# A change to a kernel

A Trainium2 kernel in raw Bass. Each change is traced through the code before it is run; then its result is given, and at the end why.

## The inputs

The reference program's inputs, by name, type and shape:

~~~text
L0_attn_x: float32 [4, 1024, 1024]
L0_attn_wq_w: float32 [1024, 1024]
L0_attn_wq_b: float32 [1024]
L0_attn_wk_w: float32 [1024, 256]
L0_attn_wk_b: float32 [256]
L0_attn_wv_w: float32 [1024, 256]
L0_attn_wv_b: float32 [256]
L0_attn_wo_w: float32 [1024, 1024]
L0_attn_wo_b: float32 [1024]
L0_ffn_router_w: float32 [4, 1024]
L0_ffn_A: float32 [4, 16, 1024]
L0_ffn_B: float32 [4, 1024, 16]
L0_c: float32 [4, 1024]
L0_wmod: float32 [1024, 6144]
~~~

## The kernel

This version passes the check below. Parts that the changes do not touch are left out, as marked.

~~~python
import math
from contextlib import ExitStack
from dataclasses import dataclass
from typing import Any
import concourse.bass as bass
from concourse import mybir
ALU = mybir.AluOpType
ACT = mybir.ActivationFunctionType
F32 = mybir.dt.float32
F32R = mybir.dt.float32r
BF16 = mybir.dt.bfloat16
AX_X = mybir.AxisListType.X
P = 128
EPS = 1e-5
GATE_FLOOR = 0.25
def is_int(i, value):
    return isinstance(i, int) and i == value
@dataclass
class Ahead:
# ... lines 20 to 28 left out
    s_ready: Any
    max_done: Any
    m_turned: Any
    m_ready: Any
    m_hi_done: Any
    m_back_done: Any
    m_lo_done: Any
# ... lines 36 to 42 stand in the diff
        sp.dma_start(rows[:, b, :, :], m_rows[32 * b:32 * b + 32, :].bitcast(F32)).then_inc(landed, 16)
@dataclass
class Meet:
    a_f: Any
    a_hi: Any
    a_lo: Any
    x_sb: Any
# ... lines 50 to 60 stand in the diff
    a_ready: Any
def adaln_block(nc, x, w_q, w_k, w_v, w_o, b_q, b_k, b_v, b_o, lora_in, lora_out, c_t, w_mod, ident_in, earlier_in, out):
    NTOK, D = x.shape
    NB = c_t.shape[2]
    S = NTOK // NB
    KT = D // P
    NKV = w_k.shape[1]
    HD = 32
    REP = D // NKV
    G = NKV // HD
    E = 4
    R = lora_out.shape[0] // E
    BLK = 512
# ... lines 74 to 76 left out
    NIT = NB * G
# ... lines 78 to 82 left out
    att_d = nc.dram_tensor("att_d", (NIT, P, S), F32, kind="Internal").ap()
    mod_raw_d = nc.dram_tensor("mod_raw_d", (4, NB, D), F32, kind="Internal").ap()
    mod_gate_d = nc.dram_tensor("mod_gate_d", (4, NB, D), F32, kind="Internal").ap()
    with ExitStack() as whole:
        def keep(name, shape, dt):
            return whole.enter_context(nc.sbuf_tensor(name, shape, dt))
        def sem(name):
            return whole.enter_context(nc.semaphore(name))
        ident = keep("ident", [P, P], F32)
        q_at = -(-nc.sbuf_base // 32) * 32
        q_st = keep("q_st", [3 * HD + 2, 4, 2, S], F32R)
        k_at = q_at + 8 * S * 4
# ... lines 95 to 103 left out
        s_ps = whole.enter_context(nc.psum_tensor("s_ps", [P, 2, S], F32))
        ahead = Ahead(q_st, k_st, mx, m_parts, m_t, m_rows, s_ps, [sem(f"q_in{u}") for u in range(4)],
# ... lines 106 to 110 left out
        wo_hi = keep("wo_hi", [P, KT, D], F32R)
        wo_at = nc.sbuf_base
        wo_lo = keep("wo_lo", [P, KT, D], F32R)
        assert nc.sbuf_base == wo_at + KT * D * 4
        wo_f = nc.alloc_sbuf_tensor_at("wo_f", [P, KT, D], F32, offset=wo_at)
        p_at = nc.sbuf_base
        back_ps = whole.enter_context(nc.psum_tensor("back_ps", [P, 4, 512], F32))
        def at(name, shape, dt, offset):
            return nc.alloc_sbuf_tensor_at(name, shape, dt, offset=offset)
        meet = Meet(at("a_f", [P, 2, KT, P], F32, q_at),
# ... lines 121 to 134 stand in the diff
            def _(sp):
                attention[0](sp)
                ending[0](sp)
            @block.gpsimd
            def _(pool):
                attention[1](pool)
                ending[1](pool)
# ... lines 142 to 153 left out
def project(nc, x, w_q, w_k, w_v, b_q, b_k, b_v, c_t, w_mod, ident_in, ident,
            q_hi_d, q_lo_d, k_hi_d, k_lo_d, v_d, mod_raw_d, mod_gate_d, ahead, q_at, k_at, m_at):
    NTOK, D = x.shape
    NB = c_t.shape[2]
    KT = D // P
    NKV = w_k.shape[1]
    KVT = NKV // P
    HD = 32
    G = NKV // HD
    NW = D + 2 * NKV
    BLK = 512
    HALF = 256
# ... lines 166 to 180 left out
    PREPARE_FIRST = {-1: [("fetch", 0)], 3: [("stats", 0)], 4: [("norm", 0)],
                     5: [("turn", 0, 0), ("turn", 0, 1), ("turn", 0, 2)],
                     6: [("turn", 0, 3), ("turn", 0, 4), ("turn", 0, 5)],
                     7: [("turn", 0, 6), ("turn", 0, 7), ("fetch", 1)], 8: [("stats", 1)], 9: [("norm", 1)],
                     10: [("turn", 1, 0), ("turn", 1, 1), ("turn", 1, 2)],
# ... lines 186 to 193 stand in the diff
        if kt == KT // 2:
            FIRST += [("shift", 1)]
        FIRST += [("w", kt), ("turn", 0, kt), ("turn", 1, kt)]
        if kt >= 1:
            FIRST += [("first", kt - 1)]
        if kt < KT // 2:
            FIRST += [("modulate", 1, 2 * kt), ("modulate", 1, 2 * kt + 1)]
    FIRST += [("first", KT - 1)]
    RING = [("mod", 0, kt) for kt in range(KT)]
# ... lines 203 to 207 left out
    def loaded(item):
        at = RING.index(item)
# ... lines 210 to 214 left out
    def events(prepare, modulate, first=False, last=False):
# ... lines 216 to 234 left out
    with ExitStack() as ctx:
        def sb(name, shape, dt):
            return ctx.enter_context(nc.sbuf_tensor(name, shape, dt))
        def sem(name):
            return ctx.enter_context(nc.semaphore(name))
        def at(name, shape, dt, offset):
            return nc.alloc_sbuf_tensor_at(name, shape, dt, offset=offset)
# ... lines 242 to 292 left out
        o_ready = sem("o_ready")
# ... lines 294 to 304 left out
        with nc.Block() as block:
            @block.sync
            def _(sp):
                def fetch(half):
                    if not is_int(half, 0):
                        sp.wait_ge(turned, half * KT)
# ... lines 311 to 313 left out
                sp.dma_start(ident[:, :], ident_in).then_inc(small_in, 16)
                sp.dma_start(bias_qk[:, 0:QG], b_q).then_inc(small_in, 16)
                sp.dma_start(bias_qk[:, QG:QK], b_k).then_inc(small_in, 16)
                sp.dma_start(bias_v[:, :], b_v.partition_broadcast(P)).then_inc(small_in, 16)
                def load(item):
                    at = RING.index(item)
# ... lines 320 to 328 left out
                    if item[0] == "mod":
                        half, kt = item[1:]
# ... lines 331 to 348 left out
                def do(i, b, par, evs, vec):
                    cols = slice(par * BLK, (par + 1) * BLK)
                    for ev in evs:
# ... lines 352 to 358 left out
                        elif ev[0] == "group" and ev[1] < QK:
# ... lines 360 to 368 left out
                            sp.dma_start(dst_hi[rows, cols], o_hi[:, g % 2, :].bitcast(F32)).then_inc(qk_out[g % 2], 16)
                            sp.wait_ge(o_lo_done, i * QK + (g + 1))
                            sp.dma_start(dst_lo[rows, cols], o_lo[:, g % 2, :].bitcast(F32)).then_inc(qk_out[g % 2], 16)
# ... lines 372 to 377 left out
                        elif ev[0] == "pairs":
                            for s in range(2):
                                sp.wait_ge(qk_out[s], 2 * (32 * QK // 2))
                            sp.wait_ge(o_ready, i * NG)
# ... lines 382 to 411 left out
            def _(act):
                act.wait_ge(small_in, 80)
                nc.scalar.activation(ce[:, :, :], cs[:, :, :], ACT.Exp, scale=-1.0).then_inc(c_exp, 1)
                def weights(ch):
                    slot, kt = slot_of(("w", ch)), ch % KT
                    act.wait_ge(stage_in[slot], loaded(("w", ch)))
                    cols = slice(0, D) if ch < KT else slice(D, NW)
                    nc.scalar.copy(w_hi[:, kt, cols], stage[:, slot, 0:cols.stop - cols.start])\
                      .then_inc(w_hi_done, 1)
                def do(i, b, par, evs, vec):
                    for ev in evs:
                        if ev[0] == "stats":
                            half = i * 2 + (2 + ev[1])
                            act.wait_ge(stats_done, half + 1)
# ... lines 426 to 438 left out
                        elif ev[0] == "turn":
                            hf, kt = ev[1:]
                            tile = tile_at(i, hf, kt)
                            if kt == 0 and hf == 0 and not is_int(i, -1):
                                act.wait_ge(o_ready, i * NG)
# ... lines 444 to 454 left out
            def _(pool):
                def weights(ch):
                    slot, kt = slot_of(("w", ch)), ch % KT
                    pool.wait_ge(w_hi_done, ch + 1)
                    nc.gpsimd.tensor_tensor(w_lo[:, kt, D:NW], stage[:, slot, 0:NW - D],
                                            w_hi[:, kt, D:NW].bitcast(F32),
                                            ALU.subtract).then_inc(wkv_lo_done, 1)
                def do(i, b, par, evs, vec):
                    for ev in evs:
                        if ev[0] == "turn":
                            hf, kt = ev[1:]
                            tile = tile_at(i, hf, kt)
                            cols = slice(hf * HALF, (hf + 1) * HALF)
# ... lines 468 to 482 left out
            def _(dve):
# ... lines 484 to 489 left out
                nc.vector.tensor_tensor(cr[:, :, :], cs[:, :, :], ce[:, :, :], ALU.mult).then_inc(c_step, 1)
# ... lines 491 to 493 left out
                def do(i, b, par, evs, vec):
                    for ev in evs:
                        if ev[0] == "stats":
                            half = i * 2 + (2 + ev[1])
                            xs = normed(i, ev[1])
                            if not is_int(i, -1):
                                dve.wait_ge(x_in, half * 16)
# ... lines 501 to 506 left out
                            dve.wait_ge(ln_step, half * 2 + 1)
# ... lines 508 to 511 left out
                        elif ev[0] == "norm":
                            half = i * 2 + (2 + ev[1])
                            dve.wait_ge(std_done, half + 1)
                            nc.vector.reciprocal(rstd[:, :], std[:, :]).then_inc(ln_step, 1)
                            dve.wait_ge(ln_step, half * 2 + 2)
# ... lines 517 to 540 left out
                        elif ev[0] == "turn":
# ... lines 542 to 547 left out
                            at = b + par
                            nc.vector.tensor_scalar(h_f[:, bank, :], t_ps[:, bank, 0:HALF],
                                                    scale1[:, kt, bass.ds(at, 1)], shift[:, kt, bass.ds(at, 1)],
                                                    ALU.mult, ALU.add).then_inc(h_ready, 1)
                        elif ev[0] == "group":
                            g = ev[1]
                            dve.wait_ge(o_ready, i * NG + (g + 1))
# ... lines 555 to 597 left out
            def _(pe):
# ... lines 599 to 608 left out
                def first_groups(kt):
                    pe.wait_ge(h_lo_done, 2 * kt + 2)
                    pe.wait_ge(wq_lo_done, kt + 1)
                    for g in range(OBANKS):
# ... lines 613 to 615 left out
                        if kt == KT - 1:
                            last.then_inc(o_ready, 1)
                def do(i, b, par, evs, vec):
                    for ev in evs:
                        if ev[0] == "turn":
                            hf, kt = ev[1:]
                            half = i * 2 + (2 + hf)
                            tile = tile_at(i, hf, kt)
                            pe.wait_ge(xn_ready, half + 1)
# ... lines 625 to 663 left out
                        elif ev[0] == "group":
# ... lines 665 to 671 left out
                            for kt in range(KT):
                                for n, (h, w) in enumerate(((h_hi, w_hi), (h_hi, w_lo), (h_lo, w_hi))):
                                    begin, end = kt == 0 and n == 0, kt == KT - 1 and n == 2
# ... lines 675 to 682 left out
                            last.then_inc(o_ready, 1)
                        elif ev[0] == "mod":
                            part = ev[1]
                            if part == 0 and not (is_int(vec, 0)):
                                pe.wait_ge(row_ready, vec)
                            for s in range(SLOTS):
                                pe.wait_ge(stage_in[s], vec * 32 + (stage_base[s] + 16 * (part + 1)))
                                for j in range(4):
                                    last = nc.tensor.matmul(m_ps[32 * j:32 * j + 32, 0:HALF],
                                                            c_rep[:, part * SLOTS + s, :],
                                                            stage[:, s, j * HALF:(j + 1) * HALF],
                                                            start=(part == 0 and s == 0),
                                                            stop=(part == 1 and s == SLOTS - 1))
                                last.then_inc(stage_used, 1)
# ... lines 697 to 703 stand in the diff
    REP = P // HD
    KT = w_o.shape[0] // P
    D = w_o.shape[1]
    SCALE = float(HD) ** -0.5
    QW = 512
    NQW = S // QW
    HEADS = REP // NQW
    NPAIR = NIT * REP // HEADS
    NKT = S // P
    STEPS = NKT
# ... lines 714 to 717 left out
    NS = HEADS * NKT
# ... lines 719 to 721 left out
    TWO = 3
    TWO_STEPS = (5, 6, 7)
    SUM_STEP = 7
# ... lines 725 to 740 stand in the diff
        if is_int(pair, 0):
            at = sum(START_STEPS[:s])
            part = START_PLAN[at:at + START_STEPS[s]]
        else:
            part = STEADY_PLAN[2 * s:2 * s + 2]
        return [(pair + by, (slot + by) % QR, e) for by, e in part
                if not isinstance(pair, int) or pair + by < NPAIR]
    def sb(name, shape, dt):
        return ctx.enter_context(nc.sbuf_tensor(name, shape, dt))
    def sem(name):
        return ctx.enter_context(nc.semaphore(name))
    q_st, k_st, mx, s_ps = ahead.q_st, ahead.k_st, ahead.mx, ahead.s_ps
    m_parts, m_t, m_rows = ahead.m_parts, ahead.m_t, ahead.m_rows
    m_back_done, m_ready = ahead.m_back_done, ahead.m_ready
    p_t = sb("p_t", [P, NKT, REP, QW], F32)
    p_sum = sb("p_sum", [P, 2, REP, QW], F32)
    num_sb = sb("num_sb", [P, 2, QW], F32)
    den_t = sb("den_t", [P, QW // 32, 32], F32)
# ... lines 759 to 764 stand in the diff
    st_ps, num_ps, den_ps = back_ps[:, 0:2, :], back_ps[:, 2, :], back_ps[:, 3, :]
    q_in, k_in, s_ready, max_done = ahead.q_in, ahead.k_in, ahead.s_ready, ahead.max_done
    m_turned, m_hi_done, m_lo_done, m_in = ahead.m_turned, ahead.m_hi_done, ahead.m_lo_done, ahead.m_in
# ... lines 768 to 774 left out
    num_done = sem("num_done")
    sum_done = sem("sum_done")
    sum_used = sem("sum_used")
    two_done = sem("two_done")
# ... lines 779 to 786 left out
    def pairs(eng, do):
        for pair in range(QR):
# ... lines 789 to 792 left out
        for pair in range(NPAIR - QR, NPAIR):
# ... lines 794 to 796 left out
    def sync(sp):
# ... lines 798 to 812 left out
        def store(pair, par):
            sp.wait_ge(a_ready, pair + 1)
            for h in range(NQW):
                sp.dma_start(att_d.rearrange("i p s -> (i p) s")[bass.ds(pair * (HEADS * HD), HEADS * HD),
                                                                 h * QW:(h + 1) * QW],
                             a_sb[h * HEADS * HD:(h + 1) * HEADS * HD, par, :]).then_inc(a_out[par], 16)
        def load_a(T):
            src = att_d.rearrange("i p s -> (i p) s")[0:KT * P, T * P:(T + 1) * P]
            sp.dma_start(meet.a_f[:, T % 2, :, :], src.rearrange("(k p) s -> p k s", p=P)).then_inc(meet.a_in[T % 2], 16)
# ... lines 822 to 825 left out
        def do(pair, slot, it, group):
# ... lines 827 to 833 left out
            if slot % 2 == 1 and not is_int(it, NIT - 1):
                if not below(pair, 2):
                    sp.wait_ge(num_done, (pair - 1) * STEPS)
                load_v(it + 1, 1 - u)
            if is_int(pair, 0):
                sp.dma_start(wo_f[:, :, :], w_o.rearrange("(k p) n -> p k n", p=P)).then_inc(wo_in, 16)
            if is_int(pair, NPAIR - 3):
                for par in range(2):
                    sp.wait_ge(a_out[par], 16 * NQW * NPAIR // 8)
# ... lines 843 to 858 stand in the diff
                for T in range(4):
                    sp.dma_start(meet.x_sb[:, T, :], x[T * P:(T + 1) * P, :]).then_inc(meet.x_in[T], 16)
# ... lines 861 to 868 stand in the diff
        for u in range(2):
            sp.wait_ge(a_out[u], 16 * NQW * NPAIR // 2)
    def gpsimd(pool):
        nc.gpsimd.memset(ones[:, :], 1.0).then_inc(consts, 1)
        def join(pair, par):
            pool.wait_ge(sum_done, pair * SUMS + SUMS)
            pool.wait_ge(two_done, pair * REP + REP)
# ... lines 876 to 879 left out
        def do(pair, slot, it, group):
# ... lines 881 to 883 left out
            for n, kt in enumerate(ADDED[1:]):
                if is_int(pair, NPAIR - 1) and kt in LATE:
                    continue
                pool.wait_ge(exp_done, pair * TILES + (kt * REP + REP))
# ... lines 888 to 897 left out
        def divide(pair, par):
            pool.wait_ge(rden_step, pair * 2 + 2)
            pool.wait_ge(num_taken, pair + 1)
            if not below(pair, 2):
# ... lines 902 to 908 stand in the diff
            if is_int(n, 0):
                act.wait_ge(wo_in, 16)
            nc.scalar.copy(columns(wo_hi, n), columns(wo_f, n)).then_inc(wo_hi_done, 1)
        def tile_hi(T):
            act.wait_ge(meet.a_in[T], 16)
            nc.scalar.copy(meet.a_hi[T][:, :, :], meet.a_f[:, T, :, :]).then_inc(meet.a_hi_done, 1)
        def max_hi(pair, slot):
            act.wait_ge(max_done, pair * NS + NS)
            act.wait_ge(m_turned, pair)
            nc.scalar.copy(m_parts[:, 0:NS], mx[:, 2 * (slot % 2), :]).then_inc(m_hi_done, 1)
# ... lines 919 to 925 left out
        def take_num(pair, par):
            act.wait_ge(num_done, pair * STEPS + STEPS)
# ... lines 928 to 930 left out
        def do(pair, slot, it, group):
            for s in range(STEPS):
                if not below(pair, 1):
                    act.wait_ge(num_done, (pair - 1) * STEPS + (s + 1))
                    if s in ADDED:
                        act.wait_ge(sum_done, (pair - 1) * SUMS + max(ADDED.index(s), 1))
                    else:
# ... lines 938 to 944 stand in the diff
                for c in range(REP):
                    act.wait_ge(st_ready, pair * TILES + (s * REP + c + 1))
                    nc.scalar.activation(p_t[:, s, c, :], st_ps[:, c % 2, :], ACT.Exp, scale=SCALE)\
# ... lines 948 to 956 left out
    def vector(dve):
        def maximum(pair, slot, e):
            if e == 0 and not below(pair, 2):
                dve.wait_ge(m_turned, pair - 1)
            dve.wait_ge(s_ready, pair * NS + (e + 1))
# ... lines 962 to 971 left out
        def add_two(pair, c):
            dve.wait_ge(exp_done, pair * TILES + ((TWO + 1) * REP + c + 1))
            if c == 0 and not below(pair, 1):
                dve.wait_ge(joined, pair * 16)
            nc.vector.tensor_reduce(two_sum[:, c, :], p_t[:, TWO:TWO + 2, c, :].rearrange("p s q -> p q s"),
                                    AX_X, ALU.add).then_inc(two_done, 1)
# ... lines 978 to 997 left out
        def tile_lo(T):
            dve.wait_ge(meet.a_hi_done, T + 1)
            nc.vector.tensor_tensor(meet.a_lo[T][:, :, :], meet.a_f[:, T, :, :], meet.a_hi[T][:, :, :].bitcast(F32),
                                    ALU.subtract).then_inc(meet.a_lo_done, 1)
        def do(pair, slot, it, group):
            for s in range(STEPS):
# ... lines 1004 to 1016 left out
                if s == NEGATE_STEP and not is_int(pair, NPAIR - 1):
                    turn_max(pair + 1)
                for item in maxima[2:]:
# ... lines 1020 to 1026 stand in the diff
        pairs(dve, do)
        add_two(NPAIR - 1, REP - 1)
        for pair in (NPAIR - 2, NPAIR - 1):
            for piece in range(3):
                divide(pair, piece)
    def tensor(pe):
        pe.wait_ge(consts, 1)
        def entry(pair, slot, e, n):
# ... lines 1035 to 1038 left out
            if n == 0 and not (is_int(pair, 0) and e < 2):
                pe.wait_ge(max_done, pair * NS + (e - 1))
            jj, t = e // NKT, e % NKT
            part = nc.tensor.matmul(s_ps[:, e % 2, n * QW:(n + 1) * QW],
# ... lines 1043 to 1045 left out
            if n == NQW - 1:
                part.then_inc(s_ready, 1)
        def scores(pair, slot, s, c):
            h, jj = c // HEADS, c % HEADS
            if not (below(pair, 1) and s == 0 and c < 2):
                pe.wait_ge(exp_done, pair * TILES + (s * REP + c - 1))
# ... lines 1052 to 1056 left out
        def add_num(pair, slot, s):
            pe.wait_ge(exp_done, pair * TILES + (s * REP + REP))
# ... lines 1059 to 1066 left out
            last.then_inc(num_done, 1)
        def add_sum(pair, par):
            last = is_int(pair, NPAIR - 1)
            if last:
                pe.wait_ge(sum_done, pair * SUMS + SUMS - len(LATE))
                pe.wait_ge(den_taken, NPAIR - 1)
# ... lines 1073 to 1080 left out
        def add_two(pair):
            pe.wait_ge(two_done, pair * REP + REP)
            for c in range(REP):
                nc.tensor.matmul(den_ps[c * HD:(c + 1) * HD, :], ones[:, :], two_sum[:, c, :],
                                 start=False, stop=False)
            for kt in LATE:
                for c in range(REP):
                    done = nc.tensor.matmul(den_ps[c * HD:(c + 1) * HD, :], ones[:, :], p_t[:, kt, c, :],
                                            start=False, stop=kt == LATE[-1])
# ... lines 1090 to 1108 stand in the diff
                if not (below(pair, 1) and s == 0):
                    add_num(*before)
                if s == SUM_STEP and not below(pair, 1):
                    add_sum(pair - 1, (slot - 1) % 2)
                scores(pair, slot, s, 2)
                scores(pair, slot, s, 3)
# ... lines 1115 to 1128 stand in the diff
                    entry(*item, n)
        for c in range(2):
            scores(0, 0, 0, c)
        pairs(pe, do)
        add_num(NPAIR - 1, QR - 1, STEPS - 1)
# ... lines 1134 to 1149 stand in the diff
    XR = 4
    def at(name, shape, dt, offset):
        return nc.alloc_sbuf_tensor_at(name, shape, dt, offset=offset)
    small_at = [q_at + 7 * D * 4]
    def small(name, shape, dt):
        begin = small_at[0]
        small_at[0] = begin + -(-4 * math.prod(shape[1:]) // 32) * 32
        assert small_at[0] <= q_at + 8 * D * 4
        return at(name, shape, dt, begin)
# ... lines 1159 to 1173 stand in the diff
    eps = small("eps2", [P, 1], F32)
    stats = small("stats2", [P, 2, 6], F32)
    mv = small("mv2", [P, 2], F32)
    std = small("std2", [P, 1], F32)
    rstd = small("rstd2", [P, 1], F32)
    mid = small("mid", [P, ER + E], F32)
# ... lines 1180 to 1190 left out
    gmid_t = small("gmid_t", [2 * ER, 2, P], F32R)
    o_ps = s_ps
    t_ps = back_ps[:, 0:2, :].rearrange("p u n -> p (u n)")
    g_ps = back_ps[:, 2, :]
    d_ps = back_ps[:, 3, :]
    MID_T = slice(P, 2 * P)
# ... lines 1197 to 1206 stand in the diff
    a_hi_done = meet.a_hi_done
    a_lo_done = meet.a_lo_done
    o_ready = meet.o_ready
# ... lines 1210 to 1245 left out
        return table[:, bass.ds(b, 1), :].rearrange("p b n -> p (b n)")
    def sync(sp):
        for u in range(XR):
# ... lines 1249 to 1265 stand in the diff
                T, b, t = now
                u = t % 2
                sp.wait_ge(a_lo_done, T - 1)
                src = att_d.rearrange("i p s -> (i p) s")[bass.ds(b * (G * P), G * P), t * P:(t + 1) * P]
# ... lines 1270 to 1287 left out
    def gpsimd(pool):
        def do(slot, b, t):
            now = tile_of(slot, b, t, 0)
            if now and not (isinstance(now[0], int) and now[0] < 2):
                T, b, t = now
                u = t % 2
                pool.wait_ge(a_hi_done, T + 1)
# ... lines 1295 to 1316 stand in the diff
            now = tile_of(slot, b, t, 0)
            if now and not (isinstance(now[0], int) and now[0] < 2):
                T, _, tt = now
                u = tt % 2
                act.wait_ge(a_in[u], (T - u) * 8 + 16)
                act.wait_ge(o_ready, T * 2 - 2)
                nc.scalar.copy(a_hi[u][:, :, :], a_f[:, u, :, :]).then_inc(a_hi_done, 1)
# ... lines 1324 to 1334 left out
            if now:
                T, bb, tt = now
                act.wait_ge(mod_ready, 1)
                if is_int(T, 0):
                    act.wait_ge(meet.a_ready, att_d.shape[0] * 2)
# ... lines 1340 to 1346 left out
            if now:
# ... lines 1348 to 1352 left out
                nc.scalar.copy(gmid_f[ER:2 * ER, :], g_ps[ER:2 * ER, MID_T]).then_inc(gmid_taken, 1)
        slots(act, do)
    def vector(dve):
        nc.vector.memset(eps[:, :], EPS).then_inc(consts, 1)
        dve.wait_ge(bo_in, 16)
        dve.wait_ge(mod_turned, 1)
# ... lines 1359 to 1361 left out
        dve.wait_ge(ga_in[0], 16)
        def do(slot, b, t):
            now = tile_of(slot, b, t, 2)
            if now:
                T, bb, tt = now
                xs = x1[:, tt % XR, :]
                if is_int(T, TPB // 2):
                    dve.wait_ge(ga_in[1], 16 * (NB - 1))
                if not (isinstance(T, int) and T < XR):
                    dve.wait_ge(y_out[tt % XR], (T - tt % XR) * (16 // XR) + 16)
                dve.wait_ge(o_ready, T * 2 + 2)
                nc.vector.tensor_tensor(xs, o_ps[:, tt % 2, :], bo[:, :], ALU.add).then_inc(o_taken, 1)
                dve.wait_ge(o_taken, T + 1)
                nc.vector.tensor_tensor(xs, xs, batch(ga, bb), ALU.mult).then_inc(ln_step, 1)
# ... lines 1376 to 1396 left out
            if last_one:
                T, _, tt = last_one
                dve.wait_ge(gmid_taken, T + 1)
                nc.vector.tensor_tensor(gmid_t[ER:2 * ER, tt % 2, :], gmid_f[ER:2 * ER, :],
                                        gmid_t[ER:2 * ER, tt % 2, :].bitcast(F32), ALU.subtract)\
                  .then_inc(gmid_lo_done, 1)
            mids = tile_of(slot, b, t, 3)
            if mids:
# ... lines 1405 to 1411 stand in the diff
                    dve.wait_ge(r_step, T * STEPS + at[0])
                STEPS = 9
                dve.wait_ge(mid_ready, T + 1)
                step(nc.vector.tensor_copy(mid[:, :], g_ps[:, 0:ER + E]))
                logit = mid[:, ER:ER + E]
                rows = logit.unsqueeze(2).broadcast_to([P, E, E])
                cols = logit.unsqueeze(1).broadcast_to([P, E, E])
# ... lines 1419 to 1421 left out
                nc.vector.tensor_scalar(low[:, :], logit, top[:, 0:1], None, ALU.subtract).then_inc(low_ready, 1)
# ... lines 1423 to 1442 left out
        def add(now, half):
            T, _, tt = now
            cols = slice(half * HW, (half + 1) * HW)
            dve.wait_ge(d_ready, T * 2 + (half + 1))
# ... lines 1447 to 1450 left out
    def tensor(pe):
        def project_half(now, half, ks):
            T, _, tt = now
            cols = slice(half * HW, (half + 1) * HW)
            u = tt % 2
            if half == 0 and ks[0] == 0:
                pe.wait_ge(a_lo_done, T + 1)
# ... lines 1458 to 1463 left out
            if ks[-1] == KT - 1:
                last.then_inc(o_ready, 1)
        def experts_half(now, half):
            T, bb, tt = now
            if half == 0:
                if is_int(T, 0):
                    pe.wait_ge(up_step, 5)
                if is_int(tt, TPB - 1) and isinstance(T, int):
                    pe.wait_ge(up_step, 3 * NB + 2)
                pe.wait_ge(gmid_lo_done, T + 1)
            if not (is_int(T, 0) and half == 0):
                pe.wait_ge(y_ready, T * 2 + half)
# ... lines 1476 to 1481 left out
        def do(slot, b, t):
            proj, turn, mids, add = (tile_of(slot, b, t, lag) for lag in (1, 2, 3, 4))
            if proj and is_int(proj[0], 0):
                proj = None
                pe.wait_ge(mod_in, 32)
                for v in range(2):
                    last = nc.tensor.transpose(t_ps[:, v * P:v * P + NB * KT], mod_rows[:, v, :],
                                               ident[0:NB * KT, 0:NB * KT])
                last.then_inc(mod_turned, 1)
            if proj:
                project_half(proj, 0, range(KT))
# ... lines 1493 to 1499 stand in the diff
                for k in range(KT):
                    last = nc.tensor.matmul(g_ps[:, 0:ER + E], h_t[:, tt % 2, k, :], down[:, k, 0:ER + E],
                                            start=k == 0, stop=k == KT - 1)
# ... lines 1503 to 1529 left out
def kernel(L0_attn_x, L0_attn_wq_w, L0_attn_wq_b, L0_attn_wk_w, L0_attn_wk_b, L0_attn_wv_w, L0_attn_wv_b,
# ... lines 1531 to 1540 left out
    down = np.zeros((d, P), np.float32)
# ... lines 1542 to 1551 left out
        "lora_in": tiles(down),
# ... lines 1553 to 1565 left out
~~~

## The check

Each version is built for the chip and then run in the instruction-level simulator with its race detector on. The run must end, and the outputs must be finite and agree with the reference within bounds. A version can fail by a data race, a semaphore race, a deadlock, NaN or inf, wrong values, a read of memory that it has not written, or a refusal by the build. The simulator fills memory that was never written with NaN and refuses most reads of bytes that still belong to an earlier tile.

## Change 1, to the kernel above

~~~diff
--- before.py
+++ after.py
@@ -36,7 +36,7 @@
     m_in: Any
     qk_out: Any
     v_out: Any
-AHEAD = 22
+AHEAD = 24
 def put_row(sp, q_st, slot, m_rows, landed):
     rows = q_st[96:98, slot, :, :].bitcast(F32).rearrange("h j (t b r) -> h b (j t) r", b=4, r=32)
     for b in range(4):
@@ -50,11 +50,19 @@
     bo: Any
     ga: Any
     mod_rows: Any
+    down: Any
+    up_w: Any
+    up_f: Any
+    up_hi: Any
     a_in: Any
     x_in: Any
     bo_in: Any
     ga_in: Any
     mod_in: Any
+    down_in: Any
+    up_w_in: Any
+    up_in: Any
+    up_step: Any
     a_hi_done: Any
     a_lo_done: Any
     o_ready: Any
@@ -121,14 +129,17 @@
                     [at(f"a_hi{u}", [P, KT, P], F32R, q_at + (2 + 2 * u) * S * 4) for u in range(2)],
                     [at(f"a_lo{u}", [P, KT, P], F32R, q_at + (3 + 2 * u) * S * 4) for u in range(2)],
                     at("x_sb", [P, 4, D], F32, p_at),
-                    at("bo", [P, D], F32, p_at + 4 * D * 4), at("ga", [P, NB, D], F32, p_at + 5 * D * 4),
-                    at("mod_rows", [NB * KT, 2, P], F32, k_at),
+                    at("bo", [P, D], F32, p_at + 4 * D * 4), at("ga", [P, NB, D], F32, p_at + 7 * D * 4),
+                    at("mod_rows", [NB * KT, 2, P], F32, p_at + 22 * D * 4), at("down", [P, KT, P], F32, p_at + 5 * D * 4),
+                    at("up_w", [P, D], F32, p_at + 6 * D * 4), at("up_f", [P, D], F32, p_at + 11 * D * 4),
+                    at("up_hi", [P, NB, D], F32R, k_at),
                     [sem(f"a_in{u}") for u in range(2)], [sem(f"x_in{u}") for u in range(4)], sem("bo_in"),
-                    [sem(f"ga_in{u}") for u in range(2)], sem("mod_in"), sem("a_hi_done"), sem("a_lo_done"),
+                    [sem(f"ga_in{u}") for u in range(2)], sem("mod_in"), sem("down_in"), sem("up_w_in"),
+                    [sem(f"up_in{u}") for u in range(2)], sem("up_step"), sem("a_hi_done"), sem("a_lo_done"),
                     sem("o2_ready"), sem("a_ready"))
-        attention = attend(nc, whole, x, w_o, b_o, mod_raw_d, mod_gate_d, ident, wo_hi, wo_lo, wo_f,
+        attention = attend(nc, whole, x, w_o, b_o, lora_in, lora_out, mod_raw_d, mod_gate_d, ident, wo_hi, wo_lo, wo_f,
                            q_hi_d, q_lo_d, k_hi_d, k_lo_d, v_d, att_d, ahead, two_sum, back_ps, meet, p_at)
-        ending = finish(nc, whole, x, lora_in, lora_out, earlier_in, ident, wo_hi, wo_lo, att_d,
+        ending = finish(nc, whole, x, earlier_in, ident, wo_hi, wo_lo, att_d,
                         mod_gate_d, out, s_ps, back_ps, meet, q_at, k_at, p_at)
         with nc.Block() as block:
             @block.sync
@@ -186,8 +197,9 @@
                      11: [("turn", 1, 3), ("turn", 1, 4), ("turn", 1, 5)],
                      12: [("turn", 1, 6), ("turn", 1, 7)]}
     MODULATE_FIRST = {6: [("rows", 0)], 8: [("mod", 0), ("rows", 1)], 11: [("mod", 1)]}
-    BESIDE_LAST = {-1: [("pairs",)], 12: [("negate",)], 13: [("scores", AHEAD - 2), ("scores", AHEAD - 1)]}
-    BESIDE_LAST.update({2 + n // 2: [("scores", n - n % 2), ("scores", n - n % 2 + 1)] for n in range(AHEAD - 2)})
+    BESIDE_LAST = {2 + n // 2: [("scores", n - n % 2), ("scores", n - n % 2 + 1)] for n in range(AHEAD)}
+    BESIDE_LAST[-1] = [("pairs",)]
+    BESIDE_LAST[12] = [("negate",)] + BESIDE_LAST[12]
     LATE = {1 + n // 2: [("w", KT + n - n % 2), ("w", KT + n - n % 2 + 1)] for n in range(KT)}
     FIRST = [("stats", 0), ("norm", 0), ("stats", 1), ("norm", 1), ("modulate", 0), ("shift", 0)]
     for kt in range(KT):
@@ -697,7 +709,7 @@
                 stage_base = [loaded(RING[-SLOTS + slot]) for slot in range(SLOTS)]
                 do(-1, -1, 1, FIRST, None)
                 blocks(pe, do)
-def attend(nc, ctx, x, w_o, b_o, mod_raw_d, mod_gate_d, ident, wo_hi, wo_lo, wo_f,
+def attend(nc, ctx, x, w_o, b_o, lora_in, lora_out, mod_raw_d, mod_gate_d, ident, wo_hi, wo_lo, wo_f,
            q_hi_d, q_lo_d, k_hi_d, k_lo_d, v_d, att_d, ahead, two_sum, back_ps, meet, p_at):
     NIT, _, S = q_hi_d.shape
     HD = 32
@@ -725,16 +737,21 @@
     DIVIDE_STEPS = (1, 2, 3)
     DIVIDE_AFTER = 2
     NEGATE_STEP = 4
+    LORA_SCALE = 4.0
+    FIRST_STEP = STEPS - 3
+    FIRST = [4, 4, 4, 5, 5, 5, 5, 4, 4, 4, 4]
+    assert sum(FIRST) == 3 * KT * NQW
     PIECES = KT * NQW
     SPLIT_SLOT = 1
     HIGH_STEP = 2
     LOW_STEP = 4
     assert PIECES == NPAIR // QR and D == NQW * QW
     assert KT == NKT and NS == 16 and sorted(ADDED + (TWO, TWO + 1)) == list(range(NKT))
-    START_PLAN = [(1, e) for e in range(AHEAD - NS, NS)] + [(2, e) for e in range(NS // 2)]
+    LEAD = 10
+    START_PLAN = [(1, e) for e in range(AHEAD - NS, NS)] + [(2, e) for e in range(LEAD)]
     START_STEPS = [3, 3, 2, 2, 2, 2, 2, 2]
     assert sum(START_STEPS) == len(START_PLAN)
-    STEADY_PLAN = [(1, e) for e in range(NS // 2, NS)] + [(2, e) for e in range(NS // 2)]
+    STEADY_PLAN = [(1, e) for e in range(LEAD, NS)] + [(2, e) for e in range(LEAD)]
     def below(i, value):
         return isinstance(i, int) and i < value
     def beside(pair, slot, s):
@@ -759,6 +776,7 @@
     rden = sb("rden", [P, QW], F32)
     assert nc.sbuf_base == p_at + 4 * (NKT + 2) * REP * QW + 4 * 4 * QW
     v_sb = sb("v_sb", [P, 2, NKT, HD], F32)
+    assert nc.sbuf_base == p_at + 4 * 22 * D + 4 * 2 * NKT * HD
     ones = sb("ones", [P, HD], F32)
     rden_c = sb("rden_c", [P, QW // 32], F32)
     a_sb = sb("a_sb", [P, 2, QW], F32)
@@ -843,16 +861,21 @@
                 for T in range(2):
                     load_a(T)
             if is_int(pair, NPAIR - 2):
+                sp.wait_ge(num_done, pair * STEPS)
                 for v in range(2):
                     sp.dma_start(meet.mod_rows[:, v, :], mod_raw_d[1 + v].rearrange("b (k p) -> (b k) p", p=P))\
                       .then_inc(meet.mod_in, 16)
+                sp.dma_start(meet.up_hi[:, 0, :].bitcast(F32), mod_gate_d[3, 0, :].partition_broadcast(P))\
+                  .then_inc(meet.up_in[0], 16)
             if not (below(pair, 2) or is_int(pair, NPAIR - 1)):
                 store(pair - 2, slot % 2)
             if not is_int(pair, NPAIR - 1):
                 put_max(pair + 1, (slot + 1) % QR)
             else:
+                sp.wait_ge(meet.a_lo_done, 1)
                 for T in range(2, 4):
-                    sp.wait_ge(meet.a_lo_done, T - 1)
+                    if T == 3:
+                        sp.wait_ge(meet.a_lo_done, 2)
                     load_a(T)
                 sp.wait_ge(sum_done, pair * SUMS + 1)
                 sp.wait_ge(num_done, pair * STEPS + 2)
@@ -861,8 +884,14 @@
                 sp.wait_ge(sum_done, pair * SUMS + 2)
                 sp.wait_ge(num_done, pair * STEPS + 3)
                 sp.dma_start(meet.bo[:, :], b_o[0, :].partition_broadcast(P)).then_inc(meet.bo_in, 16)
-                sp.dma_start(meet.ga[:, 0, :], mod_gate_d[0, 0, :].partition_broadcast(P)).then_inc(meet.ga_in[0], 16)
+                sp.dma_start(meet.down[:, :, :], lora_in).then_inc(meet.down_in, 16)
                 store(pair - 2, slot % 2)
+                sp.wait_ge(two_done, NPAIR * REP)
+                sp.wait_ge(num_done, pair * STEPS + 5)
+                for n in range(2):
+                    sp.dma_start(meet.up_w[n * P // 2:(n + 1) * P // 2, :], lora_out).then_inc(meet.up_w_in, 16)
+                for b in range(2):
+                    sp.dma_start(meet.ga[:, b, :], mod_gate_d[0, b, :].partition_broadcast(P)).then_inc(meet.ga_in[b], 16)
         pairs(sp, do)
         store(NPAIR - 2, NPAIR % 2)
         store(NPAIR - 1, (NPAIR - 1) % 2)
@@ -902,7 +931,16 @@
                 pool.wait_ge(a_out[par], (pair - par) * (8 * NQW))
             nc.gpsimd.tensor_tensor(a_sb[:, par, :], rden[:, :], num_sb[:, par, :], ALU.mult).then_inc(a_ready, 1)
         pairs(pool, do)
+        pool.wait_ge(meet.up_w_in, 32)
+        nc.gpsimd.tensor_scalar(meet.up_w[:, :], meet.up_w[:, :], LORA_SCALE, None, ALU.mult).then_inc(meet.up_step, 1)
         divide(NPAIR - 2, NPAIR % 2)
+        pool.wait_ge(meet.up_step, 1)
+        pool.wait_ge(meet.up_in[0], 16)
+        pool.wait_ge(num_done, (NPAIR - 1) * STEPS + 6)
+        nc.gpsimd.tensor_tensor(meet.up_f[:, :], meet.up_hi[:, 0, :].bitcast(F32), meet.up_w[:, :], ALU.mult)\
+          .then_inc(meet.up_step, 1)
+        pool.wait_ge(meet.up_step, 2)
+        nc.gpsimd.tensor_copy(meet.up_hi[:, 0, :], meet.up_f[:, :]).then_inc(meet.up_step, 1)
         divide(NPAIR - 1, (NPAIR - 1) % 2)
     def scalar(act):
         def split(n):
@@ -938,7 +976,7 @@
                         act.wait_ge(two_done, (pair - 1) * REP + REP)
                 if slot == SPLIT_SLOT and s == HIGH_STEP:
                     split(group)
-                if is_int(pair, NPAIR - 2) and s == 2:
+                if is_int(pair, NPAIR - 2) and s == 1:
                     tile_hi(0)
                 if is_int(pair, NPAIR - 1) and s == 2:
                     tile_hi(1)
@@ -1020,7 +1058,7 @@
                     maximum(*item)
                 if slot == SPLIT_SLOT and s == LOW_STEP:
                     split(group)
-                if is_int(pair, NPAIR - 2) and s == LOW_STEP:
+                if is_int(pair, NPAIR - 2) and s == FIRST_STEP - 2:
                     tile_lo(0)
                 if is_int(pair, NPAIR - 1) and s == LOW_STEP:
                     tile_lo(1)
@@ -1090,19 +1128,20 @@
             done.then_inc(two_used, 1)
         def after(pair, slot, s):
             return (pair, slot, s + 1) if s < STEPS - 1 else (pair + 1, (slot + 1) % QR, 0)
-        def first_tile(part):
-            if part == 0:
+        def first_tile(begin, end):
+            if begin == 0:
                 pe.wait_ge(max_done, NPAIR * NS)
                 pe.wait_ge(wo_lo_done, PIECES)
                 pe.wait_ge(meet.a_lo_done, 1)
-            half, first = part // 4, 2 * (part % 4)
-            cols = slice(half * QW, (half + 1) * QW)
-            for k in (first, first + 1):
-                for n, (t, w) in enumerate(((meet.a_hi[0], wo_hi), (meet.a_hi[0], wo_lo), (meet.a_lo[0], wo_hi))):
-                    last = nc.tensor.matmul(s_ps[:, 0, cols], t[:, k, :], w[:, k, cols],
-                                            start=(k == 0 and n == 0), stop=(k == KT - 1 and n == 2))
-            if k == KT - 1:
-                last.then_inc(meet.o_ready, 1)
+            terms = ((meet.a_hi[0], wo_hi), (meet.a_hi[0], wo_lo), (meet.a_lo[0], wo_hi))
+            for m in range(begin, end):
+                half, k, n = m // (3 * KT), m // 3 % KT, m % 3
+                cols = slice(half * QW, (half + 1) * QW)
+                t, w = terms[n]
+                last = nc.tensor.matmul(s_ps[:, 0, cols], t[:, k, :], w[:, k, cols],
+                                        start=(k == 0 and n == 0), stop=(k == KT - 1 and n == 2))
+                if k == KT - 1 and n == 2:
+                    last.then_inc(meet.o_ready, 1)
         def do(pair, slot, it, group):
             for s in range(STEPS):
                 before = (pair, slot, s - 1) if s else (pair - 1, (slot - 1) % QR, STEPS - 1)
@@ -1115,14 +1154,19 @@
                 halves = [(item, n) for item in beside(pair, slot, s) for n in range(NQW)]
                 coming = after(pair, slot, s)
                 last = is_int(pair, NPAIR - 1) and s == STEPS - 1
+                ahead_of = 0
+                if is_int(pair, NPAIR - 1) or (is_int(pair, NPAIR - 2) and s >= FIRST_STEP):
+                    part = (pair - (NPAIR - 2)) * STEPS + s - FIRST_STEP
+                    begin, ahead_of = sum(FIRST[:part]), FIRST[part]
+                    first_tile(begin, begin + ahead_of // 2)
                 for item, n in halves[:3]:
                     entry(*item, n)
                 if not last:
                     scores(*coming, 0)
                 for item, n in halves[3:4]:
                     entry(*item, n)
-                if is_int(pair, NPAIR - 1):
-                    first_tile(s)
+                if ahead_of:
+                    first_tile(begin + ahead_of // 2, begin + ahead_of)
                 if not last:
                     scores(*coming, 1)
                 for item, n in halves[4:]:
@@ -1134,16 +1178,15 @@
         add_sum(NPAIR - 1, (NPAIR - 1) % 2)
         add_two(NPAIR - 1)
     return sync, gpsimd, scalar, vector, tensor
-def finish(nc, ctx, x, lora_in, lora_out, earlier_in, ident, wo_hi, wo_lo, att_d, mod_gate_d, out,
+def finish(nc, ctx, x, earlier_in, ident, wo_hi, wo_lo, att_d, mod_gate_d, out,
            s_ps, back_ps, meet, q_at, k_at, p_at):
     NTOK, D = x.shape
     KT = D // P
     NB = mod_gate_d.shape[1]
     G = att_d.shape[0] // NB
     E = 4
-    ER = lora_out.shape[0]
+    ER = meet.up_w.shape[0] // 2
     R = ER // E
-    LORA_SCALE = 4.0
     NT = NTOK // P
     TPB = NT // NB
     HW = 512
@@ -1159,15 +1202,11 @@
     def sem(name):
         return ctx.enter_context(nc.semaphore(name))
     a_f, a_hi, a_lo, x_sb, bo, ga = meet.a_f, meet.a_hi, meet.a_lo, meet.x_sb, meet.bo, meet.ga
-    mod_rows = meet.mod_rows
-    up_w = at("up_w", [2 * ER, D], F32, p_at + 9 * D * 4)
-    up_f = at("up_f", [2 * ER, D], F32, p_at + 10 * D * 4)
-    up_lo = at("up_lo", [2 * ER, NB, D], F32R, p_at + 11 * D * 4)
-    down = at("down", [P, KT, P], F32, p_at + 15 * D * 4)
+    mod_rows, down, up_w, up_f, up_hi = meet.mod_rows, meet.down, meet.up_w, meet.up_f, meet.up_hi
+    up_lo = at("up_lo", [2 * ER, NB, D], F32R, p_at + 12 * D * 4)
     x1 = at("x1", [P, XR, D], F32, p_at + 16 * D * 4)
     h_t = at("h_t", [P, 2, KT, P], F32, p_at + 20 * D * 4)
     xn = at("xn2", [P, D], F32, q_at + 6 * D * 4)
-    up_hi = at("up_hi", [2 * ER, NB, D], F32R, k_at)
     shift2 = small("shift2", [P, NB, KT], F32)
     scale2 = small("scale2", [P, NB, KT], F32)
     earlier = small("earlier", [P, E, E], F32)
@@ -1197,10 +1236,9 @@
     bo_in = meet.bo_in
     mod_in = meet.mod_in
     ga_in = meet.ga_in
-    lora_loaded = sem("lora_loaded")
-    LORA_LOADS = 16 * (4 + NB)
+    down_in, up_in, up_step = meet.down_in, meet.up_in, meet.up_step
+    earlier_loaded = sem("earlier_loaded")
     mod_ready = sem("mod_ready")
-    up_step = sem("up_step")
     consts = sem("consts2")
     mod_turned = sem("mod_turned")
     a_in, x_in = meet.a_in, meet.x_in
@@ -1249,17 +1287,12 @@
             sp.sem_inc(y_out[u], 16)
         def tables(slot):
             if slot == 1:
+                sp.dma_start(earlier[:, :, :], earlier_in).then_inc(earlier_loaded, 16)
                 for b in range(1, NB):
+                    sp.dma_start(up_hi[:, b, :].bitcast(F32), mod_gate_d[3, b, :].partition_broadcast(2 * ER))\
+                      .then_inc(up_in[1], 16)
+                for b in range(2, NB):
                     sp.dma_start(ga[:, b, :], mod_gate_d[0, b, :].partition_broadcast(P)).then_inc(ga_in[1], 16)
-            if slot == 2:
-                sp.wait_ge(mod_turned, 1)
-                sp.dma_start(down[:, :, :], lora_in).then_inc(lora_loaded, 16)
-                sp.dma_start(earlier[:, :, :], earlier_in).then_inc(lora_loaded, 16)
-                for n in range(2):
-                    sp.dma_start(up_w[n * ER:(n + 1) * ER, :], lora_out).then_inc(lora_loaded, 16)
-                for b in range(NB):
-                    sp.dma_start(up_hi[:, b, :].bitcast(F32), mod_gate_d[3, b, :].partition_broadcast(2 * ER))\
-                      .then_inc(lora_loaded, 16)
         def do(slot, b, t):
             now = tile_of(slot, b, t, 0)
             if now and not (isinstance(now[0], int) and now[0] < 4):
@@ -1295,22 +1328,24 @@
                 nc.gpsimd.tensor_tensor(a_lo[u][:, :, :], a_f[:, u, :, :], a_hi[u][:, :, :].bitcast(F32),
                                         ALU.subtract).then_inc(a_lo_done, 1)
             if is_int(slot, 2):
-                pool.wait_ge(lora_loaded, LORA_LOADS)
-                nc.gpsimd.tensor_scalar(up_w[:, :], up_w[:, :], LORA_SCALE, None, ALU.mult)\
-                  .then_inc(up_step, 1)
-                pool.wait_ge(up_step, 1)
+                pool.wait_ge(a_lo_done, 3)
                 nc.gpsimd.memset(up_lo[ER:2 * ER, :, :].bitcast(F32), 0.0).then_inc(up_step, 1)
-                pool.wait_ge(up_step, 2)
-            if isinstance(slot, int) and 2 <= slot < 2 + NB:
+                pool.wait_ge(up_step, 4)
+                up_low(0)
+            if isinstance(slot, int) and 3 <= slot < 2 + NB:
                 bb = slot - 2
+                if bb == 1:
+                    pool.wait_ge(up_in[1], 16 * (NB - 1))
                 nc.gpsimd.tensor_tensor(up_f[:, :], up_hi[:, bb, :].bitcast(F32), up_w[:, :], ALU.mult)\
                   .then_inc(up_step, 1)
                 pool.wait_ge(up_step, 3 * bb + 3)
                 nc.gpsimd.tensor_copy(up_hi[:, bb, :], up_f[:, :]).then_inc(up_step, 1)
                 pool.wait_ge(up_step, 3 * bb + 4)
-                nc.gpsimd.tensor_tensor(up_lo[0:ER, bb, :], up_f[0:ER, :], up_hi[0:ER, bb, :].bitcast(F32),
-                                        ALU.subtract).then_inc(up_step, 1)
-                pool.wait_ge(up_step, 3 * bb + 5)
+                up_low(bb)
+        def up_low(bb):
+            nc.gpsimd.tensor_tensor(up_lo[0:ER, bb, :], up_f[0:ER, :], up_hi[0:ER, bb, :].bitcast(F32),
+                                    ALU.subtract).then_inc(up_step, 1)
+            pool.wait_ge(up_step, 3 * bb + 5)
         slots(pool, do)
     def scalar(act):
         def do(slot, b, t):
@@ -1405,7 +1440,7 @@
                 T = mids[0]
                 at = [0]
                 if is_int(T, 0):
-                    dve.wait_ge(lora_loaded, LORA_LOADS)
+                    dve.wait_ge(earlier_loaded, 16)
                 def step(ins):
                     at[0] += 1
                     ins.then_inc(r_step, 1)
@@ -1493,7 +1528,7 @@
             if mids:
                 T, _, tt = mids
                 if is_int(T, 0):
-                    pe.wait_ge(lora_loaded, LORA_LOADS)
+                    pe.wait_ge(down_in, 16)
                 pe.wait_ge(h_ready, T + 1)
                 if not is_int(T, 0):
                     pe.wait_ge(gmid_taken, T)
~~~

### Trace

1. The hunks in order:
   - `AHEAD` goes 22 to 24.
   - `Meet` gains `down, up_w, up_f, up_hi, down_in, up_w_in, up_in, up_step`, and `ga` and `mod_rows` move.
   - `BESIDE_LAST` is rebuilt.
   - `attend` takes the lora inputs. `FIRST_STEP`, `FIRST` and `LEAD` are new, and both plans change.
   - Sync gets new loads in pairs 62 and 63.
   - Pool gets scale, multiply and copy around its last divides.
   - `tile_hi(0)` and `tile_lo(0)` move one step earlier, and `first_tile` is spread over 11 steps.
   - `finish` drops `lora_loaded` and adds `earlier_loaded`. `tables` loads at slot 1, and Pool's `up_*` work is re-cut.

2. Sizes. The `small` bound and `assert D == NQW * QW` fit S = D = 1024, QW = 512, KT = 8, REP = 4, HEADS = 2. `PIECES == NPAIR // QR` with the four-slot q ring gives NPAIR = 64, NIT = 32, NB = 4. The `Meet` constructor lists its 16 tail entries in the order of the fields.

3. Plans. `START_PLAN` is (1, 8..15) plus (2, 0..9), 18 entries, equal to 3+3+2*6. `STEADY_PLAN` is (1, 10..15) plus (2, 0..9), 16 entries, two a step. Entries (p+1, 15) now issue at step 2, before `NEGATE_STEP` 4. Entry (p+2, 0) comes at step 3. Its maximum waits `m_turned` at p+1, which the turn of pair p met in pair p-1. `AHEAD - NS` = 8 joins the last early entry (1, 7) to (1, 8) without a gap.

4. `BESIDE_LAST`: n 0..23 gives keys 2..13. Key 12 becomes negate, scores 20, 21, and key 13 is 22, 23. Pair 0's 16 maxima end at key 9, so negate still finds them issued. The bodies of these events are left out.

5. `FIRST` sums 12+20+16 = 48 = 3*8*2. Pair 62 steps 5, 6, 7 give part 0..2, and pair 63 steps 0..7 give part 3..10, the last index. Product 0 starts half 0 and 23 stops it; 24 starts half 1 and 47 stops it, so `o_ready` still gets two. Could an entry still use `s_ps[:, 0]`? Entries of pair 63 end at step 2 of pair 62, pair 64 is filtered, and `max_done >= 1024` guards the Vector reads.

6. Deadlock at that wait? Vector must finish the last maximum and `tile_lo(0)` at step 3 of pair 62. `tile_lo(0)` needs `tile_hi(0)` at ScalarE step 1, which needs `a_in[0]`, issued by sync in pair 61 ahead of `put_max(62)`. None of that needs Tensor work past step 5. `wo_lo_done` 16 comes in pair 61. No cycle appears.

7. `tile_hi(0)` at step 1 writes `a_hi[0]`, q slot 1 (pair 61). ScalarE has already waited `st_ready` for every tile of pair 61, so those score matmuls are complete. `a_lo[0]` follows through `a_hi_done`. Ordered.

8. Layout in units of 4096 bytes from `p_at`: `p_t[s]` is units 2s and 2s+1; `p_sum` 16..19; `num_sb` 20; `den_t` and `rden` 21; `v_sb` 22. `mod_rows` is 2*128*4 = 1024 bytes, exactly `v_sb[:, 0]`. Pairs 62 and 63 use it = 31, v slot 1. `sp.wait_ge(num_done, pair * STEPS)` = 496 means all sums through pair 61 have read slot 0. Closed.

9. `up_hi[:, 0, :]` is 4096 bytes at `k_at`. The same 496 puts all scores of it <= 30 behind it, since MATMULs complete in program order (the Trainium skill, TensorE page). The shape of `k_st` is left out; slot 1 would begin 4096 bytes on if it follows the parity of v. PE reaches 496 in pair 62 step 0 without this iteration's `put_max(63)`, which is needed only at step 7.

10. Pair 63 on sync. `down` is unit 5, in `p_t[2]`, under the waits that guarded `ga[:, 0]` there. `up_w` unit 6, `ga` 0 unit 7 and `ga` 1 unit 8 are `p_t[3]` and `p_t[4]`. Their readers are the two-tile reduction (`two_done` 256) and the numerator (`num_done` 504+5); the sums skip 3 and 4. Each transfer has data only once its full count arrives. `up_w_in` gets 2*16 = 32 and is waited at 32.

11. Does Pool waiting `up_w_in` before `divide(62)` form a cycle? Sync needs `a_ready` 62 (divide 61, inside the loop), `two_done` 256 and `num_done` 509. Vector issues `add_two(63, 3)` before its divides 62 and 63, so nothing sync needs lies behind Pool's `divide(62)`. Closed.

12. Pool writes `up_f`, unit 11, the upper half of `p_t[5]`, after `num_done` 504+6, so numerator steps 0..5 have read it. Pool's own sum of tile 5 is earlier on its queue, and `pool.wait_ge(meet.up_step, 1)`, on the increment of the scale issued after that sum, covers it. Can the denominator's late matmuls read tile 5? `LATE` of `attend` is left out. If it held 5, its read after `add_sum` would be unordered with this write; nothing printed shows that it does.

13. `up_step`: scale 1, multiply 2, copy 3; in `finish`, memset 4, `up_low(0)` 5. Batch 1 waits 6, 7, 8; batch 3 ends at 14 = `3 * NB + 2`. The Tensor wait of 5 is met by the memset and low part 0. `pool.wait_ge(a_lo_done, 3)` follows Pool's own T = 2 subtraction in slot 2, which makes the third increment.

14. The memset and `up_lo` cover units 12..15, tiles 6 and 7. Removing `lora_loaded` takes a wait away. Pool has passed `divide(63)`, whose `rden_step` 128 rests on the finished denominator and whose `num_taken` 64 rests on the finished numerator. The late reads are behind it.

15. `tables` slot 1 follows `store(63)`, hence `a_ready` 64, so `k_st` and q slot 3 are free. `mod_turned` had guarded `mod_rows` under `up_hi`; they no longer overlap. `ga_in[1]` totals 16+32 = 48, `up_in[1]` totals 48, and both are waited at 48. `ga` 2 and 3 lie in units 9 and 10, also after `a_ready` 64. `earlier` has its own 16, `down_in` 16.

16. No printed fault stands. The riskiest access is Pool's early write of `up_f` into `p_t[5]`, held by `pool.wait_ge(num_done, (NPAIR - 1) * STEPS + 6)` and dependent on the unseen `LATE`. The early load of `up_hi[:, 0, :]` over `k_st` comes next, held by `sp.wait_ge(num_done, pair * STEPS)`. The forecast is a pass.

Verdict before the run: it passes the check (chance of passing: 77 in 100).

### Result

The version passed the check. It also gave the right result on a Trainium2 chip.

## Why change 1 passed

A near version deadlocked:

~~~text
DeadlockException: Deadlock detected!
simulate(): machine quiescent with 50 timeline(s) still parked — deadlock:
  core 0 I-4603: parked on SemWait { wait: SyncWait { sync_type: semaphore, id: 109, ant_name: Some("m_ready"), wait_mode: sem_ge_imm, wait_value: Some(2), wait_reg: None }, receive_overhead_ns: 0 }
  core 0 I-5185: parked on SemWait { wait: SyncWait { sync_type: semaphore, id: 175, ant_name: Some("exp_done"), wait_mode: sem_ge_imm, wait_value: Some(8), wait_reg: None }, receive_overhead_ns: 35 }
[cut]
~~~

From that version to this one:

~~~diff
--- before.py
+++ after.py
@@ -198,6 +198,7 @@
                      12: [("turn", 1, 6), ("turn", 1, 7)]}
     MODULATE_FIRST = {6: [("rows", 0)], 8: [("mod", 0), ("rows", 1)], 11: [("mod", 1)]}
-    BESIDE_LAST = {-1: [("pairs",)], 12: [("negate",)], 13: [("scores", AHEAD - 2), ("scores", AHEAD - 1)]}
-    BESIDE_LAST.update({2 + n // 2: [("scores", n - n % 2), ("scores", n - n % 2 + 1)] for n in range(AHEAD - 2)})
+    BESIDE_LAST = {2 + n // 2: [("scores", n - n % 2), ("scores", n - n % 2 + 1)] for n in range(AHEAD)}
+    BESIDE_LAST[-1] = [("pairs",)]
+    BESIDE_LAST[12] = [("negate",)] + BESIDE_LAST[12]
     LATE = {1 + n // 2: [("w", KT + n - n % 2), ("w", KT + n - n % 2 + 1)] for n in range(KT)}
     FIRST = [("stats", 0), ("norm", 0), ("stats", 1), ("norm", 1), ("modulate", 0), ("shift", 0)]
~~~

The version most easily breaks in `BESIDE_LAST`. With `AHEAD` = 24, `2 + n // 2` runs over keys 2 to 13, so key 12, which carries `("negate",)`, also receives scores 20 and 21.

The near version kept the old form: a literal with `12: [("negate",)]`, then `BESIDE_LAST.update(...)` for n below `AHEAD - 2` = 22. Those n give keys 2 to 12. A dict update replaces a value, so `negate` disappeared with no build error. In the kernel before the change n stayed below 20, the keys ended at 11, and `negate` survived.

Here the dict is filled first, and `BESIDE_LAST[12] = [("negate",)] + BESIDE_LAST[12]` keeps both.

The message fits: I-4603 is parked on `m_ready` at 2 and I-5185 on `exp_done` at 8. Likely the missing event starts the first pair's maximum row towards `m_ready`, and the attention engines starve behind it. The event's body is left out, and the message gives neither the engines nor the counts reached. The only printed lines that differ are these.

The deciding rule comes from the code, as ordinary Python dict behaviour; the message shows its effect. This version passed in the simulator and, separately, gave the right result on the chip.

The trace in hindsight. The forecast was right. Step 4 held the deciding place: it counted "keys 2..13" and "key 12 becomes negate, scores 20, 21". It did not observe that the old update form would have dropped `negate` at 24, and the last step ranked other places as riskiest.

Step 2 is false in "its 16 tail entries": from `down` to `a_ready` the fields and the arguments are 17 each, and their orders agree.

Steps 4, 9 and 12 lean on left-out lines: the event bodies, the shape of `k_st`, and `LATE` in `attend`. The pass, with the race detector on, settles the doubt over `up_f` and the early `up_hi` load for the simulated run only. The chip's right result shows no harm in that run.

To carry over. When a constant widens a computed range of dict keys in an event schedule, list the keys and check whether a later assignment or `update` replaces an entry holding a one-off event that another engine's wait depends on.
